# A change to a kernel

A Trainium2 kernel in raw Bass for eight cores. Each change is traced through the code before it is run; then its result is given, and at the end why.

## The inputs

From the reference program:

~~~python
kernel_name = 'mk_recurrent_d1_jaxref_4096_5c5c5e'
def setup_inputs(seed: int = 0):
    np.random.seed(seed)
    _w = jnp.asarray
    def _L0_attn_setup():
        import jax, jax.numpy as jnp
        import numpy as np
        BLOCK_H = 32
        BLOCK_W = 32
        N_FEAT = 4096
        K_FEAT = 4096
        key = jax.random.key(seed)
        k1, k2, k3 = jax.random.split(key, 3)
        data = jax.random.normal(k1, (4, 1024, K_FEAT), dtype=jnp.float32)
        weight = jax.random.normal(k2, (N_FEAT, K_FEAT), dtype=jnp.float32) * 0.02
        nb, kb = (N_FEAT // BLOCK_H, K_FEAT // BLOCK_W)
        block_pattern = jax.random.randint(k3, (nb, kb), 0, 2, dtype=jnp.int32)
        mask = jnp.repeat(jnp.repeat(block_pattern, BLOCK_H, axis=0), BLOCK_W, axis=1)
        return {'data': data, 'weight': weight, 'mask': mask}
    _L0_attn_in = _L0_attn_setup()
    def _L0_ffn_setup():
        import jax, jax.numpy as jnp
        import numpy as np
        HIDDEN = 4096
        INTER = 11008
        B, S = (2, 1024)
        key = jax.random.key(seed)
        ks = jax.random.split(key, 7)
        x = jax.random.normal(ks[0], (B, S, HIDDEN), dtype=jnp.float32)
        w_gate = jax.random.randint(ks[1], (INTER, HIDDEN), -127, 128, dtype=jnp.int32)
        w_up = jax.random.randint(ks[2], (INTER, HIDDEN), -127, 128, dtype=jnp.int32)
        w_down = jax.random.randint(ks[3], (HIDDEN, INTER), -127, 128, dtype=jnp.int32)
        s_gate = jax.random.uniform(ks[4], (INTER,), dtype=jnp.float32) * 0.02 + 0.001
        s_up = jax.random.uniform(ks[5], (INTER,), dtype=jnp.float32) * 0.02 + 0.001
        s_down = jax.random.uniform(ks[6], (HIDDEN,), dtype=jnp.float32) * 0.02 + 0.001
        return {'x': x, 'w_gate': w_gate, 's_gate': s_gate, 'w_up': w_up, 's_up': s_up, 'w_down': w_down, 's_down': s_down}
    _L0_ffn_in = _L0_ffn_setup()
    _d = {
        "L0_attn_data": _L0_attn_in["data"],
        "L0_attn_weight": _L0_attn_in["weight"],
        "L0_attn_mask": _L0_attn_in["mask"],
        "L0_ffn_w_gate": _L0_ffn_in["w_gate"],
        "L0_ffn_s_gate": _L0_ffn_in["s_gate"],
        "L0_ffn_w_up": _L0_ffn_in["w_up"],
        "L0_ffn_s_up": _L0_ffn_in["s_up"],
        "L0_ffn_w_down": _L0_ffn_in["w_down"],
        "L0_ffn_s_down": _L0_ffn_in["s_down"],
    }
    _x0 = _d["L0_attn_data"]
    _d["L0_attn_data"] = jax.random.normal(jax.random.fold_in(jax.random.key(seed), 1), (4, 2048, 4096), dtype=_x0.dtype)
    del _x0
    return _d
~~~

## The kernel

This version passes the check below.

~~~python
import numpy as np
import ml_dtypes
from contextlib import ExitStack
import concourse.bass as bass
import concourse.mybir as mybir
from concourse.bass_utils import run_bass_kernel_spmd
F32 = mybir.dt.float32
F16 = mybir.dt.float16
BF16 = mybir.dt.bfloat16
I32 = mybir.dt.int32
AF = mybir.ActivationFunctionType
ALU = mybir.AluOpType
AX = mybir.AxisListType
NCORES = 8
T = 1024
D = 4096
NI = 11008
NPR = 43
EPS = 1e-5
NA, NC = 2 * NPR, 16
UC, UD = NA, NA + NC
KCH = (15, 14, 14)
KOF = (0, 15, 29)
NU = UD + 48
BANK = (0, 1, 2, 0, 1, 2, 3)
SPROD = (0, 1, 2, 5, 6)
SIN = ((0, 1, 1), (2, 3, 1), (2, 1, 1), (3, 1, -1), (0, 2, -1))
TTS = (0, 4, 1, 5, 2, 6, 3, 7)
def kind(n):
    if n < UC:
        return "u" if n % 2 else "g"
    return "c" if n < UD else "d"
def npass(n):
    return (n - UD) // 16
def nks(n):
    return KCH[npass(n)] if n >= UD else 16
def build_nc():
    nc = bass.Bass("TRN2", target_bir_lowering=False)
    din = lambda n, s, d: nc.dram_tensor(n, s, d, kind="ExternalInput").ap()
    d_x = din("x", [T, D], F32)
    d_xT = din("xT", [16, 128, 2048], F32)
    d_hwt = din("hwt", [16, 4, 128, 2048], F32)
    d_mask = din("mask", [D, D], I32)
    d_hwg = din("hwg", [NPR, 4, 128, 2048], I32)
    d_hwu = din("hwu", [NPR, 4, 128, 2048], I32)
    d_hwd = [din(f"hwd{c}", [16, 4, 128, KCH[c] * 128], I32) for c in range(3)]
    d_sg = din("sgc", [128, NA], F32)
    d_su = din("suc", [128, NA], F32)
    d_sd = din("sdc", [128, 32], F32)
    d_e32 = din("e32f", [128, D], BF16)
    d_gm4 = din("gmat4", [128, 4], F32)
    d_idn = din("identh", [128, 128], F16)
    d_out = nc.dram_tensor("outT", [16, 128, 2048], F32, kind="ExternalOutput").ap()
    d_h = nc.dram_tensor("hcd", [7, 128, NPR * 512], BF16, kind="Internal").ap()
    d_s = nc.dram_tensor("sTd", [16, 128, 2048], BF16, kind="Internal").ap()
    d_pt = nc.dram_tensor("ptd", [16, 128, 2048], F32, kind="Internal").ap()
    with ExitStack() as top:
        sem = lambda n: top.enter_context(nc.semaphore(n))
        sems = lambda n, k: [sem(f"{n}{i}") for i in range(k)]
        cst_ld = sems("cst_ld", 5)
        x_ld = sems("x_ld", 6)
        sqv, rst, agg, nrm_a, nrm_p = sem("sqv"), sem("rst"), sem("agg"), sem("nrm_a"), sem("nrm_p")
        bns, rcp = sem("bns"), sem("rcp")
        ptr, xcp, xcmb = sem("ptr"), sem("xcp"), sem("xcmb")
        w_ld = sems("w_ld", 8)
        s_ok, prod, cp = sem("s_ok"), sem("prod"), sem("cp")
        q1, r1, q2, r2 = sem("q1"), sem("r1"), sem("q2"), sem("r2")
        t11, o11, t22, o22 = sem("t11"), sem("o11"), sem("t22"), sem("o22")
        sil_ok, hs, cmb, hc_st = sem("sil_ok"), sem("hs"), sem("cmb"), sem("hc_st")
        mk_ld = sems("mk_ld", 2)
        mred, mmm, mth, mex, mcp, e32_ld = (sem("mred"), sem("mmm"), sem("mth"), sem("mex"),
                                            sem("mcp"), sem("e32_ld"))
        wt_ld = sems("wt_ld", 3)
        wm, cc, s_st = sem("wm"), sem("cc"), sem("s_st")
        hx_ld = sems("hx_ld", 7)
        dcp, d21, d12 = sem("dcp"), sem("d21"), sem("d12")
        o_st = sems("o_st", 2)
        pt_ld, st_ld, xt_ld = sem("pt_ld"), sem("st_ld"), sem("xt_ld")
        gsl, fmul, fadd = sem("gsl"), sem("fmul"), sem("fadd")
        base = (nc.sbuf_base + 63) // 64 * 64
        at = lambda n, s, d, o: nc.alloc_sbuf_tensor_at(n, s, d, offset=base + o)
        K = 1024
        X = [at(f"X{i}", [128, 8192], F16, 16 * K * i) for i in range(7)]
        H = [at(f"H{i}", [128, 8192], BF16, 16 * K * i) for i in range(7)]
        f0 = 112 * K
        raw = [at(f"raw{i}", [128, 2048], BF16, f0 + 4 * K * i) for i in range(4)]
        f0 += 16 * K
        sg_c = at("sg_c", [128, NA], F32, f0)
        su_c = at("su_c", [128, NA], F32, f0 + 352)
        sd_c = at("sd_c", [128, 32], F32, f0 + 704)
        gm4 = at("gm4", [128, 4], F32, f0 + 832)
        idn = at("idn", [128, 128], F16, f0 + 864)
        bmf = at("bmf", [128, 128], BF16, f0 + 1120)
        red = [at(f"red{i}", [128, 128], F32, f0 + 1376 + 512 * i) for i in range(2)]
        bst = [at(f"bst{i}", [128, 48], F32, f0 + 2400 + 192 * i) for i in range(2)]
        mv = at("mv", [128, 16], F32, f0 + 2784)
        sqt = at("sqt", [128, 8], F32, f0 + 2848)
        rstd = at("rstd", [128, 8], F32, f0 + 2880)
        nmr = at("nmr", [128, 8], F32, f0 + 2912)
        epsc = at("epsc", [128, 1], F32, f0 + 2944)
        u0 = f0 + 3 * K
        xs = [at(f"xs{i}", [128, D], F32, u0 + o * K) for i, o in enumerate((16, 32, 0))]
        xn = [at(f"xn{i}", [128, D], F16, u0 + (48 + 8 * i) * K) for i in range(2)]
        tm12 = at("tm12", [128, 2048], F16, u0 + 64 * K)
        tm21 = at("tm21", [128, 2048], F16, u0 + 68 * K)
        S = [at(f"S{i}", [128, 2048], BF16, u0 + 4 * K * i) for i in range(4)]
        raw += [at(f"raw{4 + i}", [128, 2048], BF16, u0 + (16 + 4 * i) * K) for i in range(4)]
        m2, m5, m1 = [at(n, [128, 512], F32, u0 + o * K) for n, o in (("m2", 32), ("m5", 34), ("m1", 36))]
        C11 = at("C11", [128, 512], F32, u0 + 38 * K)
        C22 = at("C22", [128, 512], F32, u0 + 40 * K)
        st = at("st", [128, 2048], BF16, u0 + 38 * K)
        mk = [at(f"mk{i}", [128, 1024], I32, u0 + (42 + 4 * i) * K) for i in range(2)]
        e32 = at("e32", [128, D], BF16, u0 + 42 * K)
        me = at("me", [128, 4096], BF16, u0 + 50 * K)
        sil = at("sil", [128, 2048], F32, u0 + 58 * K)
        hc = at("hc", [128, 7 * 512], BF16, u0 + 66 * K)
        hb = at("hb", [128, 1024], BF16, u0 + 73 * K)
        wts = [at(f"wts{i}", [128, 2048], F32, u0 + o * K) for i, o in enumerate((42, 58, 66))]
        ot = [at(f"ot{i}", [128, 2048], F32, u0 + o * K) for i, o in enumerate((42, 58))]
        pt = at("pt", [128, 2048], F32, u0 + 50 * K)
        xt = at("xt", [128, 2048], F32, u0 + 66 * K)
        bk = [nc.alloc_psum_tensor(f"bk{i}", [128, 512], F32) for i in range(8)]
        trb = [b.bitcast(F16) for b in bk]
        def bank(n, s):
            return bk[(4 * n + s) % 7]
        def slot(n, b):
            return (4 * n + b) % 8
        def w_cnt(n, b):
            return 16 * sum(1 for m in range(n % 2, n + 1, 2) if kind(m) != "c")
        def x4(t, j):
            return t[:, :].rearrange("p (k t) -> p k t", t=512)[:, :, j * 128:(j + 1) * 128]
        def k16(t):
            return t[:, :].rearrange("p (k t) -> p k t", t=128)
        WT_SLOT = [0] * 4 + [(i + 1) % 3 for i in range(60)]
        WT_USE = [sum(1 for j in range(i + 1) if WT_SLOT[j] == WT_SLOT[i]) for i in range(64)]
        WT_PREV = [max([j for j in range(i) if WT_SLOT[j] == WT_SLOT[i]], default=None) for i in range(64)]
        with nc.Block("all") as blk:
            @blk.sync
            def _(sy):
                def xload(tt):
                    for h in range(2):
                        if tt >= 3:
                            sy.wait_ge(nrm_p if h else nrm_a, tt - 2)
                        sy.dma_start(xs[tt % 3][:, h * 2048:(h + 1) * 2048],
                                     d_x[TTS[tt] * 128:(TTS[tt] + 1) * 128, h * 2048:(h + 1) * 2048]
                                     ).then_inc(x_ld[2 * (tt % 3) + h], 16)
                xload(0)
                for i, (t, d) in enumerate([(idn, d_idn), (sg_c, d_sg), (su_c, d_su), (sd_c, d_sd),
                                            (gm4, d_gm4)]):
                    sy.dma_start(t[:, :], d).then_inc(cst_ld[i], 16)
                for tt in range(1, 8):
                    xload(tt)
                sy.wait_ge(nrm_a, 8)
                sy.wait_ge(nrm_p, 8)
                sy.wait_ge(ptr, 32)
                for c in range(128):
                    if c >= 2:
                        sy.wait_ge(mred, c - 1)
                    sy.dma_start(mk[c % 2][:, :],
                                 d_mask[(c // 4) * 128:(c // 4 + 1) * 128, (c % 4) * 1024:(c % 4 + 1) * 1024]
                                 ).then_inc(mk_ld[c % 2], 16)
                sy.wait_ge(mred, 128)
                sy.dma_start(e32[:, :], d_e32).then_inc(e32_ld, 16)
                for i in range(64):
                    if i == 0:
                        sy.wait_ge(mex, 8)
                    elif WT_PREV[i] is not None:
                        sy.wait_ge(wm, WT_PREV[i] + 1)
                    else:
                        sy.wait_ge(hs, 4 * NPR)
                        sy.wait_ge(cmb, 5 * NPR)
                        sy.wait_ge(hc_st, 16 * NPR)
                    sy.dma_start(wts[WT_SLOT[i]][:, :], d_hwt[i // 4, i % 4]
                                 ).then_inc(wt_ld[WT_SLOT[i]], 16)
                sy.wait_ge(hc_st, 16 * NPR)
                def hload(c, i):
                    sy.wait_ge(prod, 7 * (UD + 16 * c - 1) + i + 1)
                    sy.dma_start(H[i][:, 0:KCH[c] * 512],
                                 d_h[i, :, KOF[c] * 512:(KOF[c] + KCH[c]) * 512]).then_inc(hx_ld[i], 16)
                def pload(n):
                    v = (n - UD) % 16
                    first = n == UD + 16
                    if first:
                        sy.wait_ge(wm, 64)
                    else:
                        sy.wait_ge(d12, n - UD - 16)
                        sy.wait_ge(r2, n - UD - 16)
                    p = n - 16
                    sy.wait_ge(o_st[p % 2], 16 * ((p - UD) // 2 + 1))
                    sy.dma_start(pt[:, :], d_pt[v]).then_inc(pt_ld, 16)
                def sxload(n):
                    v = (n - UD) % 16
                    if n == UD + 32:
                        sy.wait_ge(s_st, 16 * 16)
                        sy.wait_ge(wm, 64)
                    else:
                        sy.wait_ge(fadd, 2 * (n - UD - 32))
                    sy.dma_start(st[:, :], d_s[v]).then_inc(st_ld, 16)
                    sy.dma_start(xt[:, :], d_xT[v]).then_inc(xt_ld, 16)
                for i in range(7):
                    hload(0, i)
                for c in (1, 2):
                    for i in range(5):
                        hload(c, i)
                    pload(UD + 16 * c)
                    for i in (5, 6):
                        hload(c, i)
                    for v in range(16):
                        if c == 2:
                            sxload(UD + 32 + v)
                        if v < 15:
                            pload(UD + 16 * c + v + 1)
                for i in range(2):
                    sy.wait_ge(o_st[i], 16 * 24)
            @blk.gpsimd
            def _(gp):
                def wload(n):
                    for b in range(4):
                        if n in (0, 1):
                            if n == 1:
                                gp.wait_ge(nrm_a, 7)
                                gp.wait_ge(nrm_p, 7)
                        else:
                            m = n - 2
                            gp.wait_ge(s_ok, 5 * m + (5, 4, 5, 4)[b])
                            if b in (1, 2):
                                gp.wait_ge(prod, 7 * m + (0, 4, 5)[b])
                        k = nks(n) * 128
                        if kind(n) == "d":
                            src = d_hwd[npass(n)][(n - UD) % 16, b]
                        else:
                            src = (d_hwg if kind(n) == "g" else d_hwu)[n // 2, b]
                        gp.dma_start(raw[slot(n, b)][:, 0:k], src).then_inc(w_ld[slot(n, b)], 16)
                for tt in range(8):
                    gp.wait_ge(rcp, tt + 1)
                    gp.wait_ge(x_ld[2 * (tt % 3) + 1], 16 * (tt // 3 + 1))
                    if tt >= 2:
                        gp.wait_ge(ptr, 4 * (tt - 2) + 4)
                    gp.tensor_scalar(xn[tt % 2][:, 2048:], xs[tt % 3][:, 2048:], mv[:, 2 * tt:2 * tt + 1],
                                     rstd[:, tt:tt + 1], ALU.subtract, ALU.mult).then_inc(nrm_p, 1)
                    if tt == 5:
                        wload(0)
                for n in range(1, NU):
                    if kind(n) != "c":
                        wload(n)
            @blk.tensor
            def _(te):
                te.wait_ge(cst_ld[0], 16)
                for tt in range(8):
                    for k in range(4):
                        te.wait_ge(nrm_p if k >= 2 else nrm_a, tt + 1)
                        if tt >= 2:
                            te.wait_ge(xcp, 4 * (tt - 2) + k + 1)
                        for c in range(8):
                            ins = te.transpose(trb[4 * (tt % 2) + k][:, c * 128:(c + 1) * 128],
                                               xn[tt % 2][:, (8 * k + c) * 128:(8 * k + c + 1) * 128],
                                               idn[:, :])
                        ins.then_inc(ptr, 1)
                te.wait_ge(cst_ld[4], 16)
                for n in range(NU):
                    kd = kind(n)
                    nk = nks(n)
                    for i in range(7):
                        if i in SPROD:
                            o = 5 * n + SPROD.index(i)
                            te.wait_ge(s_ok, o + 1)
                            A = S[o % 4]
                        else:
                            b = 1 if i == 3 else 2
                            if kd == "c":
                                te.wait_ge(wm, 4 * (n - UC) + b + 1)
                            else:
                                te.wait_ge(w_ld[slot(n, b)], w_cnt(n, b))
                            A = raw[slot(n, b)]
                        if n == 0:
                            if i < 2:
                                te.wait_ge(xcp, (26, 32)[i])
                            else:
                                te.wait_ge(xcmb, 15 + (0, 0, 2, 1, 3, 5, 4)[i])
                        if kd == "d" and (n - UD) % 16 == 0:
                            te.wait_ge(hx_ld[i], 16 * (npass(n) + 1))
                        B = H[i] if kd == "d" else X[i]
                        s = BANK[i]
                        if i in (0, 1, 2, 6):
                            e = 4 * n + s - 7
                            if e >= 0:
                                te.wait_ge(o22 if e % 4 in (1, 3) else o11, e // 4 + 1)
                        else:
                            te.wait_ge(cp, 3 * n + i - 2)
                        for k in range(nk):
                            ins = te.matmul(bank(n, s)[:, :], A[:, k * 128:(k + 1) * 128],
                                            B[:, k * 512:(k + 1) * 512],
                                            start=(k == 0 and i in (0, 1, 2, 6)), stop=(k == nk - 1),
                                            skip_group_check=True)
                        ins.then_inc(prod, 1)
                        if i == 0 and n < 2 * 40:
                            pr = n // 2
                            if kd == "u" and pr < 32:
                                te.wait_ge(mred, 4 * pr + 4)
                                if pr >= 1:
                                    te.wait_ge(mth, pr)
                                te.matmul(bk[7][:, 0:4], red[pr % 2][:, :], gm4[:, :],
                                          start=True, stop=True).then_inc(mmm, 1)
                            if kd == "g" and pr >= 32:
                                e = pr - 32
                                te.wait_ge(e32_ld, 16)
                                te.wait_ge(mth, 32)
                                if e >= 1:
                                    te.wait_ge(mcp, e)
                                for k in range(4):
                                    kt = 4 * e + k
                                    ins = te.matmul(bk[7][:, k * 128:(k + 1) * 128],
                                                    e32[:, kt * 128:(kt + 1) * 128], bmf[:, :],
                                                    start=True, stop=True, skip_group_check=True)
                                ins.then_inc(mex, 1)
            @blk.scalar
            def _(sc):
                def copies(tt):
                    jp, th = tt // 2, tt % 2
                    j = TTS[tt] % 4
                    for k in range(4):
                        sc.wait_ge(ptr, 4 * tt + k + 1)
                        if th == 0:
                            dst = x4(X[0], j)[:, 8 * k:8 * k + 8, :] if k < 2 else k16(tm21)[:, 8 * k - 16:8 * k - 8, :]
                        else:
                            dst = k16(tm12)[:, 8 * k:8 * k + 8, :] if k < 2 else x4(X[1], j)[:, 8 * k - 16:8 * k - 8, :]
                        if jp >= 1 and (th == 0) == (k >= 2):
                            sc.wait_ge(xcmb, 5 * jp)
                        sc.activation(dst, trb[4 * th + k][:, :].rearrange("p (k t) -> p k t", t=128),
                                      AF.Copy).then_inc(xcp, 1)
                for tt in range(8):
                    sc.wait_ge(agg, tt + 1)
                    sc.activation(sqt[:, tt:tt + 1], mv[:, 2 * tt + 1:2 * tt + 2], AF.Sqrt,
                                  bias=epsc[:, 0:1]).then_inc(sqv, 1)
                    sc.wait_ge(rst, tt + 1)
                    sc.wait_ge(x_ld[2 * (tt % 3)], 16 * (tt // 3 + 1))
                    if tt >= 2:
                        sc.wait_ge(ptr, 4 * (tt - 2) + 2)
                    sc.activation(xn[tt % 2][:, 0:2048], xs[tt % 3][:, 0:2048], AF.Identity,
                                  bias=nmr[:, tt:tt + 1], scale=rstd[:, tt:tt + 1]).then_inc(nrm_a, 1)
                    if tt >= 1:
                        copies(tt - 1)
                copies(7)
                sc.wait_ge(xcmb, 20)
                for n in range(NU):
                    kd = kind(n)
                    v = (n - UD) % 16
                    ps = npass(n) if kd == "d" else -1
                    sc.wait_ge(prod, 7 * n + 1)
                    if n >= 1:
                        sc.wait_ge(o11, n)
                    sc.activation(m2[:, :], bank(n, 0)[:, :], AF.Copy).then_inc(cp, 1)
                    if kd in "gc" and n >= 2 and n <= UC:
                        pr = n // 2 - 1
                        sc.wait_ge(cmb, 5 * pr + 5)
                        sc.dma_start(d_h[:, :, pr * 512:(pr + 1) * 512].rearrange("i p t -> p i t"),
                                     hc[:, :].rearrange("p (i t) -> p i t", i=7)).then_inc(hc_st, 16)
                    if n > UC and n <= UD:
                        sc.wait_ge(cc, 2 * (n - UC))
                        sc.wait_ge(o22, n)
                        sc.dma_start(d_s[n - 1 - UC], st[:, :]).then_inc(s_st, 16)
                    if n > UD and n <= UD + 32:
                        sc.wait_ge(o22, n)
                        if n <= UD + 16:
                            sc.wait_ge(dcp, 2 * (n - UD))
                        sc.dma_start(d_pt[(n - 1 - UD) % 16], ot[(n - 1) % 2][:, :]
                                     ).then_inc(o_st[(n - 1) % 2], 16)
                    sc.wait_ge(prod, 7 * n + 2)
                    sc.activation(m5[:, :], bank(n, 1)[:, :], AF.Copy).then_inc(cp, 1)
                    sc.wait_ge(prod, 7 * n + 3)
                    if n >= 1:
                        sc.wait_ge(o22, n)
                    sc.activation(m1[:, :], bank(n, 2)[:, :], AF.Copy).then_inc(cp, 1)
                    if kd == "g":
                        pr = n // 2
                        col = sg_c[:, 2 * pr:2 * pr + 1], sg_c[:, 2 * pr + 1:2 * pr + 2]
                        if 32 <= pr < 40:
                            e = pr - 32
                            sc.wait_ge(mex, e + 1)
                            sc.activation(
                                me[:, :].rearrange("p (n k b) -> p k n b", n=32, k=32)[:, 4 * e:4 * e + 4],
                                bk[7][:, :].rearrange("p (k n b) -> p k n b", k=4, n=32),
                                AF.Copy).then_inc(mcp, 1)
                        if n == 0:
                            sc.wait_ge(cst_ld[1], 16)
                        sc.wait_ge(prod, 7 * n + 4)
                        if pr >= 1:
                            sc.wait_ge(hs, 4 * pr)
                        sc.activation(sil[:, 1024:1536], bank(n, 0)[:, :], AF.Silu, scale=col[1]
                                      ).then_inc(sil_ok, 1)
                        sc.wait_ge(prod, 7 * n + 5)
                        sc.activation(sil[:, 512:1024], bank(n, 1)[:, :], AF.Silu, scale=col[0]
                                      ).then_inc(sil_ok, 1)
                        sc.wait_ge(o11, n + 1)
                        sc.activation(sil[:, 0:512], C11[:, :], AF.Silu, scale=col[0]).then_inc(sil_ok, 1)
                        sc.wait_ge(o22, n + 1)
                        sc.activation(sil[:, 1536:2048], C22[:, :], AF.Silu, scale=col[1]).then_inc(sil_ok, 1)
                    if kd == "c":
                        sc.wait_ge(prod, 7 * n + 4)
                        if n > UC:
                            sc.wait_ge(s_st, 16 * (n - UC))
                        else:
                            sc.wait_ge(hs, 4 * NPR)
                        sc.activation(st[:, 1024:1536], bank(n, 0)[:, :], AF.Copy).then_inc(cc, 1)
                        sc.wait_ge(prod, 7 * n + 5)
                        sc.activation(st[:, 512:1024], bank(n, 1)[:, :], AF.Copy).then_inc(cc, 1)
                    if ps == 0:
                        sc.wait_ge(prod, 7 * n + 4)
                        if n >= UD + 2:
                            sc.wait_ge(o_st[n % 2], 16 * ((n - UD) // 2))
                        else:
                            sc.wait_ge(wm, 64)
                        sc.activation(ot[n % 2][:, 1024:1536], bank(n, 0)[:, :], AF.Copy).then_inc(dcp, 1)
                        sc.wait_ge(prod, 7 * n + 5)
                        sc.activation(ot[n % 2][:, 512:1024], bank(n, 1)[:, :], AF.Copy).then_inc(dcp, 1)
                    if ps == 2:
                        col = sd_c[:, 2 * v:2 * v + 1], sd_c[:, 2 * v + 1:2 * v + 2]
                        o = ot[n % 2]
                        sc.wait_ge(d21, n - UD - 15)
                        sc.activation(o[:, 1024:1536], o[:, 1024:1536], AF.Silu, scale=col[1]).then_inc(gsl, 1)
                        sc.wait_ge(d12, n - UD - 15)
                        sc.activation(o[:, 512:1024], o[:, 512:1024], AF.Silu, scale=col[0]).then_inc(gsl, 1)
                        sc.wait_ge(o11, n + 1)
                        sc.activation(o[:, 0:512], o[:, 0:512], AF.Silu, scale=col[0]).then_inc(gsl, 1)
                        if v >= 1:
                            sc.wait_ge(fadd, 2 * v)
                            sc.dma_start(d_out[v - 1], ot[(n - 1) % 2][:, :]).then_inc(o_st[(n - 1) % 2], 16)
                        sc.wait_ge(o22, n + 1)
                        sc.activation(o[:, 1536:2048], o[:, 1536:2048], AF.Silu, scale=col[1]).then_inc(gsl, 1)
                sc.wait_ge(fadd, 32)
                sc.dma_start(d_out[15], ot[(NU - 1) % 2][:, :]).then_inc(o_st[(NU - 1) % 2], 16)
            @blk.vector
            def _(ve):
                ve.memset(epsc[:, :], EPS).then_inc(bns, 1)
                def stats(tt):
                    for g in range(8):
                        if g % 4 == 0:
                            ve.wait_ge(x_ld[2 * (tt % 3) + g // 4], 16 * (tt // 3 + 1))
                        ve.bn_stats(bst[tt % 2][:, 6 * g:6 * g + 6],
                                    xs[tt % 3][:, g * 512:(g + 1) * 512]).then_inc(bns, 1)
                    ve.wait_ge(bns, 1 + 8 * (tt + 1))
                    ve.bn_aggr(mv[:, 2 * tt:2 * tt + 2], bst[tt % 2][:, :]).then_inc(agg, 1)
                def rs(tt):
                    ve.wait_ge(sqv, tt + 1)
                    ve.reciprocal(rstd[:, tt:tt + 1], sqt[:, tt:tt + 1]).then_inc(rcp, 1)
                    ve.wait_ge(rcp, tt + 1)
                    ve.scalar_tensor_tensor(nmr[:, tt:tt + 1], mv[:, 2 * tt:2 * tt + 1], -1.0,
                                            rstd[:, tt:tt + 1], ALU.mult, ALU.mult).then_inc(rst, 1)
                def xcombos(tt):
                    j = TTS[tt] % 4
                    ve.wait_ge(xcp, 4 * tt + 4)
                    if tt % 2 == 0:
                        ve.tensor_tensor(x4(X[3], j), k16(tm21), x4(X[0], j), ALU.subtract).then_inc(xcmb, 1)
                    else:
                        ve.tensor_tensor(x4(X[2], j), x4(X[0], j), x4(X[1], j), ALU.add).then_inc(xcmb, 1)
                        ve.tensor_tensor(x4(X[4], j), k16(tm12), x4(X[1], j), ALU.subtract).then_inc(xcmb, 1)
                        ve.tensor_tensor(x4(X[6], j), x4(X[0], j), k16(tm12), ALU.add).then_inc(xcmb, 1)
                        ve.tensor_tensor(x4(X[5], j), k16(tm21), x4(X[1], j), ALU.add).then_inc(xcmb, 1)
                for tt in range(8):
                    stats(tt)
                    if tt >= 2:
                        xcombos(tt - 2)
                    rs(tt)
                xcombos(6)
                xcombos(7)
                def ssum(n, j):
                    if n >= NU:
                        return
                    b0, b1, sg = SIN[j]
                    for b in (b0, b1):
                        if kind(n) == "c":
                            ve.wait_ge(wm, 4 * (n - UC) + b + 1)
                        else:
                            ve.wait_ge(w_ld[slot(n, b)], w_cnt(n, b))
                    o = 5 * n + j
                    if o >= 4:
                        ve.wait_ge(prod, 7 * ((o - 4) // 5) + SPROD[(o - 4) % 5] + 1)
                    else:
                        ve.wait_ge(nrm_a, 8)
                        ve.wait_ge(nrm_p, 8)
                    k = nks(n) * 128
                    ve.tensor_tensor(S[o % 4][:, 0:k], raw[slot(n, b0)][:, 0:k], raw[slot(n, b1)][:, 0:k],
                                     ALU.add if sg > 0 else ALU.subtract).then_inc(s_ok, 1)
                def maskw(n, b):
                    i = 4 * (n - UC) + b
                    ve.wait_ge(wt_ld[WT_SLOT[i]], 16 * WT_USE[i])
                    ve.wait_ge(mcp, 8)
                    m = n - 2
                    ve.wait_ge(s_ok, 5 * m + (5, 4, 5, 4)[b])
                    if b in (1, 2):
                        ve.wait_ge(prod, 7 * m + (0, 4, 5)[b])
                    nt = 2 * (n - UC) + (1, 1, 0, 0)[b]
                    half = (0, 1, 0, 1)[b]
                    mb = bass.AP(me.ap().tensor, nt * 128 + half * 64, [[4096, 128], [1, 64], [0, 32]])
                    ve.tensor_tensor(raw[slot(n, b)][:, :].rearrange("p (a c) -> p a c", c=32),
                                     wts[WT_SLOT[i]][:, :].rearrange("p (a c) -> p a c", c=32),
                                     mb, ALU.mult).then_inc(wm, 1)
                def mreduce(c):
                    ve.wait_ge(mk_ld[c % 2], 16 * (c // 2 + 1))
                    if c >= 8:
                        ve.wait_ge(mmm, c // 4 - 1)
                    ve.tensor_reduce(red[(c // 4) % 2][:, (c % 4) * 32:(c % 4 + 1) * 32],
                                     mk[c % 2][:, :].rearrange("p (s e) -> p s e", e=32),
                                     AX.X, ALU.add).then_inc(mred, 1)
                def fin_mul(n):
                    o = ot[n % 2]
                    w = n - UD - 32
                    ve.wait_ge(gsl, 4 * w + 4)
                    ve.wait_ge(st_ld, 16 * (w + 1))
                    for h in range(2):
                        ve.tensor_tensor(o[:, h * 1024:(h + 1) * 1024], o[:, h * 1024:(h + 1) * 1024],
                                         st[:, h * 1024:(h + 1) * 1024], ALU.mult).then_inc(fmul, 1)
                def fin_add(n):
                    o = ot[n % 2]
                    w = n - UD - 32
                    ve.wait_ge(xt_ld, 16 * (w + 1))
                    for h in range(2):
                        ve.wait_ge(fmul, 2 * w + h + 1)
                        ve.tensor_tensor(o[:, h * 1024:(h + 1) * 1024], o[:, h * 1024:(h + 1) * 1024],
                                         xt[:, h * 1024:(h + 1) * 1024], ALU.add).then_inc(fadd, 1)
                for j in range(4):
                    ssum(0, j)
                for n in range(NU):
                    kd = kind(n)
                    pr = n // 2
                    ps = npass(n) if kd == "d" else -1
                    nxc = UC <= n + 1 < UD
                    o = ot[n % 2]
                    ssum(n, 4)
                    if nxc and n >= UC:
                        maskw(n + 1, 0)
                    if n == UC - 1:
                        maskw(UC, 2)
                    if nxc and n >= UC:
                        maskw(n + 1, 1)
                    ssum(n + 1, 0)
                    ve.wait_ge(cp, 3 * n + 2)
                    ve.tensor_tensor(m2[:, :], m2[:, :], m5[:, :], ALU.add).then_inc(q1, 1)
                    if nxc and n >= UC:
                        maskw(n + 1, 2)
                    if nxc:
                        maskw(n + 1, 3)
                    ssum(n + 1, 1)
                    ve.wait_ge(cp, 3 * n + 3)
                    ve.wait_ge(q1, n + 1)
                    ve.tensor_tensor(m1[:, :], m1[:, :], m2[:, :], ALU.subtract).then_inc(r1, 1)
                    if ps >= 1:
                        w = n - UD - 15
                        ve.wait_ge(pt_ld, 16 * w)
                        ve.wait_ge(r1, n + 1)
                        ve.tensor_tensor(m2[:, :], m2[:, :], pt[:, 0:512], ALU.subtract).then_inc(q2, 1)
                        ve.tensor_tensor(m1[:, :], m1[:, :], pt[:, 1536:2048], ALU.add).then_inc(r2, 1)
                    if kd == "g" and pr < 32:
                        mreduce(4 * pr)
                        mreduce(4 * pr + 1)
                    if kd == "u":
                        if pr < 32:
                            ve.wait_ge(mmm, pr + 1)
                            ve.tensor_scalar(bmf[:, 4 * pr:4 * pr + 4], bk[7][:, 0:4], 0.0, None,
                                             ALU.is_gt).then_inc(mth, 1)
                        if n == 1:
                            ve.wait_ge(cst_ld[2], 16)
                        ve.wait_ge(prod, 7 * n + 4)
                        ve.wait_ge(sil_ok, 4 * pr + 1)
                        if pr >= 1:
                            ve.wait_ge(cmb, 5 * pr)
                        ve.scalar_tensor_tensor(hb[:, 0:512], bank(n, 0)[:, :], su_c[:, 2 * pr + 1:2 * pr + 2],
                                                sil[:, 1024:1536], ALU.mult, ALU.mult).then_inc(hs, 1)
                    if ps >= 1:
                        ve.wait_ge(prod, 7 * n + 4)
                        ve.wait_ge(o_st[n % 2], 16 * ((n - UD) // 2))
                        ve.tensor_tensor(o[:, 1024:1536], bank(n, 0)[:, :], pt[:, 1024:1536],
                                         ALU.add).then_inc(d21, 1)
                    if ps == 2 and n > UD + 32:
                        fin_mul(n - 1)
                    if n == UC - 2:
                        maskw(UC, 0)
                    if kd == "g" and pr < 32:
                        mreduce(4 * pr + 2)
                        mreduce(4 * pr + 3)
                    if kd == "u":
                        ve.wait_ge(prod, 7 * n + 5)
                        ve.wait_ge(sil_ok, 4 * pr + 2)
                        ve.scalar_tensor_tensor(hb[:, 512:1024], bank(n, 1)[:, :], su_c[:, 2 * pr:2 * pr + 1],
                                                sil[:, 512:1024], ALU.mult, ALU.mult).then_inc(hs, 1)
                    if ps >= 1:
                        ve.wait_ge(prod, 7 * n + 5)
                        ve.tensor_tensor(o[:, 512:1024], bank(n, 1)[:, :], pt[:, 512:1024],
                                         ALU.add).then_inc(d12, 1)
                    if ps == 2 and n > UD + 32:
                        fin_add(n - 1)
                    ve.wait_ge(prod, 7 * n + 6)
                    ve.wait_ge(q1, n + 1)
                    if ps >= 1:
                        ve.wait_ge(q2, n - UD - 15)
                    ve.tensor_tensor(m2[:, :], bank(n, 2)[:, :], m2[:, :], ALU.subtract).then_inc(t11, 1)
                    if kd == "g":
                        ve.wait_ge(sil_ok, 4 * pr + 2)
                        dst = C11[:, :]
                    if kd == "u":
                        ve.wait_ge(sil_ok, 4 * pr + 4)
                        dst = C11[:, :]
                    if kd == "c":
                        ve.wait_ge(cc, 2 * (n - UC) + 2)
                        dst = st[:, 0:512]
                    if kd == "d":
                        if ps == 0:
                            ve.wait_ge(dcp, 2 * (n - UD) + 2)
                        dst = o[:, 0:512]
                    ve.wait_ge(t11, n + 1)
                    ve.tensor_tensor(dst, m2[:, :], bank(n, 0)[:, :], ALU.add).then_inc(o11, 1)
                    ssum(n + 1, 2)
                    if kd == "u":
                        ve.wait_ge(o11, n + 1)
                        if pr >= 1:
                            ve.wait_ge(hc_st, 16 * pr)
                        ve.scalar_tensor_tensor(hc[:, 0:512], C11[:, :], su_c[:, 2 * pr:2 * pr + 1],
                                                sil[:, 0:512], ALU.mult, ALU.mult).then_inc(hs, 1)
                        ve.wait_ge(hs, 4 * pr + 3)
                        ve.tensor_tensor(hc[:, 3072:3584], hc[:, 0:512], hb[:, 512:1024],
                                         ALU.add).then_inc(cmb, 1)
                        ve.tensor_tensor(hc[:, 1536:2048], hb[:, 0:512], hc[:, 0:512],
                                         ALU.subtract).then_inc(cmb, 1)
                    if n == UC - 2:
                        maskw(UC, 1)
                    ve.wait_ge(prod, 7 * n + 7)
                    ve.wait_ge(r1, n + 1)
                    if ps >= 1:
                        ve.wait_ge(r2, n - UD - 15)
                    ve.tensor_tensor(m1[:, :], bank(n, 3)[:, :], m1[:, :], ALU.add).then_inc(t22, 1)
                    dst = {"g": C22[:, :], "u": C22[:, :], "c": st[:, 1536:2048], "d": o[:, 1536:2048]}[kd]
                    ve.wait_ge(t22, n + 1)
                    ve.tensor_tensor(dst, m1[:, :], bank(n, 1)[:, :], ALU.add).then_inc(o22, 1)
                    ssum(n + 1, 3)
                    if kd == "u":
                        ve.wait_ge(o22, n + 1)
                        ve.scalar_tensor_tensor(hc[:, 512:1024], C22[:, :], su_c[:, 2 * pr + 1:2 * pr + 2],
                                                sil[:, 1536:2048], ALU.mult, ALU.mult).then_inc(hs, 1)
                        ve.wait_ge(hs, 4 * pr + 4)
                        ve.tensor_tensor(hc[:, 1024:1536], hc[:, 0:512], hc[:, 512:1024],
                                         ALU.add).then_inc(cmb, 1)
                        ve.tensor_tensor(hc[:, 2048:2560], hb[:, 512:1024], hc[:, 512:1024],
                                         ALU.subtract).then_inc(cmb, 1)
                        ve.tensor_tensor(hc[:, 2560:3072], hb[:, 0:512], hc[:, 512:1024],
                                         ALU.add).then_inc(cmb, 1)
                fin_mul(NU - 1)
                fin_add(NU - 1)
    nc.finalize()
    return nc
_NC_CACHE = None
def kernel(L0_attn_data, L0_attn_weight, L0_attn_mask, L0_ffn_w_gate, L0_ffn_s_gate,
           L0_ffn_w_up, L0_ffn_s_up, L0_ffn_w_down, L0_ffn_s_down):
    global _NC_CACHE
    asc = np.ascontiguousarray
    x2 = np.asarray(L0_attn_data, dtype=np.float32).reshape(NCORES * T, D)
    w = np.asarray(L0_attn_weight, dtype=np.float32)
    mask = asc(np.asarray(L0_attn_mask, dtype=np.int32))
    wg = np.asarray(L0_ffn_w_gate, dtype=np.int32)
    wu = np.asarray(L0_ffn_w_up, dtype=np.int32)
    wd = np.asarray(L0_ffn_w_down, dtype=np.int32)
    sg = np.asarray(L0_ffn_s_gate, dtype=np.float32)
    su = np.asarray(L0_ffn_s_up, dtype=np.float32)
    sd = np.asarray(L0_ffn_s_down, dtype=np.float32)
    def blocks(a):
        n = a.shape[0] // 256
        b = a.reshape(n, 2, 128, 2, 16, 128).transpose(0, 1, 3, 5, 4, 2)
        return asc(np.stack([b[:, 1, 0], b[:, 1, 1], b[:, 0, 0], b[:, 0, 1]], 1).reshape(n, 4, 128, 2048))
    wdr = wd.reshape(16, 2, 128, NPR, 2, 128)
    def dblocks(c):
        b = wdr[:, :, :, KOF[c]:KOF[c] + KCH[c]].transpose(0, 1, 4, 5, 3, 2)
        return asc(np.stack([b[:, 1, 0], b[:, 1, 1], b[:, 0, 0], b[:, 0, 1]], 1).reshape(16, 4, 128, KCH[c] * 128))
    c = np.arange(D)
    p = np.arange(128)[:, None]
    shared = dict(hwt=blocks(w), mask=mask, hwg=blocks(wg), hwu=blocks(wu),
                  hwd0=dblocks(0), hwd1=dblocks(1), hwd2=dblocks(2),
                  sgc=asc(sg.reshape(NA, 128).T), suc=asc(su.reshape(NA, 128).T),
                  sdc=asc(sd.reshape(32, 128).T),
                  e32f=(c // 32 == p).astype(ml_dtypes.bfloat16),
                  gmat4=(np.arange(4) == p // 32).astype(np.float32),
                  identh=np.eye(128, dtype=np.float16))
    in_maps = []
    for ci in range(NCORES):
        xc = asc(x2[ci * T:(ci + 1) * T])
        xT = asc(xc.T.reshape(16, 2, 128, 1024).transpose(0, 2, 1, 3).reshape(16, 128, 2048))
        in_maps.append(dict(x=xc, xT=xT, **shared))
    if _NC_CACHE is None:
        _NC_CACHE = build_nc()
    res = run_bass_kernel_spmd(_NC_CACHE, in_maps, core_ids=list(range(NCORES)))
    out = np.concatenate([np.asarray(r["outT"]).reshape(16, 128, 2, 1024).transpose(0, 2, 1, 3).reshape(D, T).T
                          for r in res.results], axis=0)
    return asc(out.reshape(4, 2048, D).astype(np.float32))
~~~

## The check

Each version is built for the chip and then run in the instruction-level simulator with its race detector on. The run must end, and the outputs must be finite and agree with the reference within bounds. A version can fail by a data race, a semaphore race, a deadlock, NaN or inf, wrong values, a read of memory that it has not written, or a refusal by the build. The simulator fills memory that was never written with NaN and refuses most reads of bytes that still belong to an earlier tile.

## Change 1, to the kernel above

~~~diff
--- before.py
+++ after.py
@@ -59,7 +59,7 @@
         sems = lambda n, k: [sem(f"{n}{i}") for i in range(k)]
         cst_ld = sems("cst_ld", 5)
         x_ld = sems("x_ld", 6)
-        sqv, rst, agg, nrm_a, nrm_p = sem("sqv"), sem("rst"), sem("agg"), sem("nrm_a"), sem("nrm_p")
+        rst, agg, nrm_a, nrm_p = sem("rst"), sem("agg"), sem("nrm_a"), sem("nrm_p")
         bns, rcp = sem("bns"), sem("rcp")
         ptr, xcp, xcmb = sem("ptr"), sem("xcp"), sem("xcmb")
         w_ld = sems("w_ld", 8)
@@ -94,10 +94,8 @@
         red = [at(f"red{i}", [128, 128], F32, f0 + 1376 + 512 * i) for i in range(2)]
         bst = [at(f"bst{i}", [128, 48], F32, f0 + 2400 + 192 * i) for i in range(2)]
         mv = at("mv", [128, 16], F32, f0 + 2784)
-        sqt = at("sqt", [128, 8], F32, f0 + 2848)
         rstd = at("rstd", [128, 8], F32, f0 + 2880)
         nmr = at("nmr", [128, 8], F32, f0 + 2912)
-        epsc = at("epsc", [128, 1], F32, f0 + 2944)
         u0 = f0 + 3 * K
         xs = [at(f"xs{i}", [128, D], F32, u0 + o * K) for i, o in enumerate((16, 32, 0))]
         xn = [at(f"xn{i}", [128, D], F16, u0 + (48 + 8 * i) * K) for i in range(2)]
@@ -140,7 +138,9 @@
                 def xload(tt):
                     for h in range(2):
                         if tt >= 3:
-                            sy.wait_ge(nrm_p if h else nrm_a, tt - 2)
+                            sy.wait_ge(nrm_a, 2 * (tt - 3) + h + 1)
+                            if h:
+                                sy.wait_ge(nrm_p, tt - 2)
                         sy.dma_start(xs[tt % 3][:, h * 2048:(h + 1) * 2048],
                                      d_x[TTS[tt] * 128:(TTS[tt] + 1) * 128, h * 2048:(h + 1) * 2048]
                                      ).then_inc(x_ld[2 * (tt % 3) + h], 16)
@@ -150,7 +150,7 @@
                     sy.dma_start(t[:, :], d).then_inc(cst_ld[i], 16)
                 for tt in range(1, 8):
                     xload(tt)
-                sy.wait_ge(nrm_a, 8)
+                sy.wait_ge(nrm_a, 16)
                 sy.wait_ge(nrm_p, 8)
                 sy.wait_ge(ptr, 32)
                 for c in range(128):
@@ -218,7 +218,7 @@
                     for b in range(4):
                         if n in (0, 1):
                             if n == 1:
-                                gp.wait_ge(nrm_a, 7)
+                                gp.wait_ge(nrm_a, 14)
                                 gp.wait_ge(nrm_p, 7)
                         else:
                             m = n - 2
@@ -232,11 +232,16 @@
                             src = (d_hwg if kind(n) == "g" else d_hwu)[n // 2, b]
                         gp.dma_start(raw[slot(n, b)][:, 0:k], src).then_inc(w_ld[slot(n, b)], 16)
                 for tt in range(8):
+                    gp.wait_ge(agg, tt + 1)
+                    gp.tensor_scalar(rstd[:, tt:tt + 1], mv[:, 2 * tt + 1:2 * tt + 2], EPS, -0.5,
+                                     ALU.add, ALU.pow).then_inc(rcp, 1)
                     gp.wait_ge(rcp, tt + 1)
+                    gp.tensor_scalar(nmr[:, tt:tt + 1], mv[:, 2 * tt:2 * tt + 1], rstd[:, tt:tt + 1], -1.0,
+                                     ALU.mult, ALU.mult).then_inc(rst, 1)
                     gp.wait_ge(x_ld[2 * (tt % 3) + 1], 16 * (tt // 3 + 1))
                     if tt >= 2:
                         gp.wait_ge(ptr, 4 * (tt - 2) + 4)
-                    gp.tensor_scalar(xn[tt % 2][:, 2048:], xs[tt % 3][:, 2048:], mv[:, 2 * tt:2 * tt + 1],
+                    gp.tensor_scalar(xn[tt % 2][:, 3072:], xs[tt % 3][:, 3072:], mv[:, 2 * tt:2 * tt + 1],
                                      rstd[:, tt:tt + 1], ALU.subtract, ALU.mult).then_inc(nrm_p, 1)
                     if tt == 5:
                         wload(0)
@@ -248,7 +253,10 @@
                 te.wait_ge(cst_ld[0], 16)
                 for tt in range(8):
                     for k in range(4):
-                        te.wait_ge(nrm_p if k >= 2 else nrm_a, tt + 1)
+                        if k == 3:
+                            te.wait_ge(nrm_p, tt + 1)
+                        else:
+                            te.wait_ge(nrm_a, 2 * tt + (1, 1, 2)[k])
                         if tt >= 2:
                             te.wait_ge(xcp, 4 * (tt - 2) + k + 1)
                         for c in range(8):
@@ -329,15 +337,13 @@
                         sc.activation(dst, trb[4 * th + k][:, :].rearrange("p (k t) -> p k t", t=128),
                                       AF.Copy).then_inc(xcp, 1)
                 for tt in range(8):
-                    sc.wait_ge(agg, tt + 1)
-                    sc.activation(sqt[:, tt:tt + 1], mv[:, 2 * tt + 1:2 * tt + 2], AF.Sqrt,
-                                  bias=epsc[:, 0:1]).then_inc(sqv, 1)
                     sc.wait_ge(rst, tt + 1)
-                    sc.wait_ge(x_ld[2 * (tt % 3)], 16 * (tt // 3 + 1))
-                    if tt >= 2:
-                        sc.wait_ge(ptr, 4 * (tt - 2) + 2)
-                    sc.activation(xn[tt % 2][:, 0:2048], xs[tt % 3][:, 0:2048], AF.Identity,
-                                  bias=nmr[:, tt:tt + 1], scale=rstd[:, tt:tt + 1]).then_inc(nrm_a, 1)
+                    for lo, hi in ((0, 2048), (2048, 3072)):
+                        sc.wait_ge(x_ld[2 * (tt % 3) + lo // 2048], 16 * (tt // 3 + 1))
+                        if tt >= 2:
+                            sc.wait_ge(ptr, 4 * (tt - 2) + hi // 1024)
+                        sc.activation(xn[tt % 2][:, lo:hi], xs[tt % 3][:, lo:hi], AF.Identity,
+                                      bias=nmr[:, tt:tt + 1], scale=rstd[:, tt:tt + 1]).then_inc(nrm_a, 1)
                     if tt >= 1:
                         copies(tt - 1)
                 copies(7)
@@ -431,21 +437,14 @@
                 sc.dma_start(d_out[15], ot[(NU - 1) % 2][:, :]).then_inc(o_st[(NU - 1) % 2], 16)
             @blk.vector
             def _(ve):
-                ve.memset(epsc[:, :], EPS).then_inc(bns, 1)
                 def stats(tt):
                     for g in range(8):
                         if g % 4 == 0:
                             ve.wait_ge(x_ld[2 * (tt % 3) + g // 4], 16 * (tt // 3 + 1))
                         ve.bn_stats(bst[tt % 2][:, 6 * g:6 * g + 6],
                                     xs[tt % 3][:, g * 512:(g + 1) * 512]).then_inc(bns, 1)
-                    ve.wait_ge(bns, 1 + 8 * (tt + 1))
+                    ve.wait_ge(bns, 8 * (tt + 1))
                     ve.bn_aggr(mv[:, 2 * tt:2 * tt + 2], bst[tt % 2][:, :]).then_inc(agg, 1)
-                def rs(tt):
-                    ve.wait_ge(sqv, tt + 1)
-                    ve.reciprocal(rstd[:, tt:tt + 1], sqt[:, tt:tt + 1]).then_inc(rcp, 1)
-                    ve.wait_ge(rcp, tt + 1)
-                    ve.scalar_tensor_tensor(nmr[:, tt:tt + 1], mv[:, 2 * tt:2 * tt + 1], -1.0,
-                                            rstd[:, tt:tt + 1], ALU.mult, ALU.mult).then_inc(rst, 1)
                 def xcombos(tt):
                     j = TTS[tt] % 4
                     ve.wait_ge(xcp, 4 * tt + 4)
@@ -460,7 +459,6 @@
                     stats(tt)
                     if tt >= 2:
                         xcombos(tt - 2)
-                    rs(tt)
                 xcombos(6)
                 xcombos(7)
                 def ssum(n, j):
@@ -476,7 +474,7 @@
                     if o >= 4:
                         ve.wait_ge(prod, 7 * ((o - 4) // 5) + SPROD[(o - 4) % 5] + 1)
                     else:
-                        ve.wait_ge(nrm_a, 8)
+                        ve.wait_ge(nrm_a, 16)
                         ve.wait_ge(nrm_p, 8)
                     k = nks(n) * 128
                     ve.tensor_tensor(S[o % 4][:, 0:k], raw[slot(n, b0)][:, 0:k], raw[slot(n, b1)][:, 0:k],
~~~

### Trace

1. Hunks in the diff's order.
 - Semaphore list: `sqv` goes.
 - SBUF: `sqt` and `epsc` go; no other offset moves.
 - `xload`: half 0 waits on `nrm_a` at 2(tt-3)+1, half 1 on `nrm_a` at 2(tt-3)+2 and on `nrm_p` at tt-2.
 - Sync, before the mask loads: `nrm_a` 8 becomes 16.
 - `wload(1)`: `nrm_a` 7 becomes 14.
 - GpSimd loop: two added `tensor_scalar`s write `rstd` (inc `rcp`) and `nmr` (inc `rst`); the xn part shrinks to columns 3072 and up.
 - Tensor: k = 3 waits on `nrm_p`, k = 0, 1, 2 on `nrm_a` at 2tt+1, 2tt+1, 2tt+2.
 - Scalar: the Sqrt goes; the normalisation becomes two ACTIVATEs, columns 0:2048 and 2048:3072, each incrementing `nrm_a`.
 - Vector: the `epsc` memset and `rs` go; `bns` target is 8(tt+1).
 - `ssum`: `nrm_a` 8 becomes 16.

2. Removed names. Does anything still use `sqv`, `sqt`, `epsc` or `rs`? `sqv` was waited on only inside `rs`; `sqt` was read only by the reciprocal; `epsc` only by the Sqrt bias; the call `rs(tt)` is gone from the loop. `bns` now receives only `bn_stats` increments, eight per tile: tt=0 waits for 8, tt=3 for 32, tt=7 for 64. The lost memset accounts for the old "1 +". No dangling reference remains.

3. Are the new GpSimd operands legal? `mv[:, 2*tt+1]`, `rstd` and `nmr` are fp32 `[128,1]` SBUF columns, and GpSimd is barred from PSUM, not from SBUF. The first op has two immediates, `EPS` and -0.5; the second a pointer scalar `rstd` and an immediate -1.0. Whether the GpSimd path accepts `ALU.pow` is something the Trainium skill does not say; nothing printed refuses it. Numerically, (var + EPS)^-0.5 matches the removed Sqrt plus reciprocal, with var near 1 for normal data, so no negative base. `nmr` = mean * rstd * -1, as before. This stays a small residual risk of a build refusal.

4. Order among the GpSimd ops. Does the `nmr` op see the fresh `rstd`? Between them stands `gp.wait_ge(rcp, tt + 1)`, and the only increment of `rcp` is the `rstd` op: values 1, 4, 8 at tt = 0, 3, 7. The Trainium skill's GPSIMD page warns that consecutive Pool instructions are no barrier between Q7 cores; the wait covers that, and partitions match anyway. The xn op reads `rstd` and `mv` after the same wait. `mv` comes from Vector's `bn_aggr`, covered by `gp.wait_ge(agg, tt + 1)`. Each tile has its own columns, so nothing is overwritten.

5. Scalar reads `nmr` and `rstd` after `sc.wait_ge(rst, tt + 1)`. Does `rst` also prove `rstd`? The `nmr` op issues only after `rcp` reached tt+1, so its completion implies the `rstd` write. That closes both operands.

6. xs reads. At tt=0 the first ACTIVATE waits on `x_ld[0]` at 16, the second on `x_ld[0 + 2048//2048]` = `x_ld[1]` at 16. At tt=4: `x_ld[2]` and `x_ld[3]` at 32. At tt=7 the same two at 48. GpSimd columns 3072: lie in half 1, and it waits on that half.

7. xs reloads. For tt=3 half 0: `nrm_a` >= 1, tile 0's first ACTIVATE, the sole normaliser of columns 0:2048 now. Half 1: `nrm_a` >= 2 and `nrm_p` >= 1, covering 2048:3072 and 3072:4096. For tt=7: half 0 needs 9, half 1 needs 10 and 5; tile 4 gives increments 9 and 10 and `nrm_p` 5. Vector's `bn_stats` reads are covered through `agg` -> `rcp` -> `rst` -> `nrm_a`. Could a reload lift `x_ld` before some wait is met? Each waiter finishes before the increment that permits the reload, so no.

8. xn contents and reuse. Transposes k cover columns 1024k to 1024k+1023: k = 0, 1 in the first ACTIVATE, k = 2 in the second, k = 3 from GpSimd. At tt=0 the waits are 1, 1, 2 and `nrm_p` 1; at tt=7 they are 15, 15, 16 and 8. On reuse, the ACTIVATEs wait on `ptr` at 4(tt-2)+2 and +3, since `hi // 1024` is 2 then 3; GpSimd waits for +4. At tt=2 that is 2, 3, 4: exactly the transposes reading each part.

9. Overlays. `raw4..7` sit on xs[0] (16K to 32K), last held by tile 6: `nrm_a` 14 and `nrm_p` 7 are exactly tile 6 done. S[0..3] sits on xs[2], and `ssum` waits for 16 and 8. `mk` covers parts of xs[1] and xn[0]; sync waits for 16, 8 and `ptr` 32. `m2` on xs[1] is written after `prod` 1, which follows `s_ok` 1, hence 16 and 8. No old count of `nrm_a` survives.

10. `rs` also took away Vector waits. Does `bst` lose an order? `bn_stats(2)` rewrites `bst[0]`, read by `bn_aggr(0)`; previously the `sqv` wait in `rs(0)` lay between. Now there is `ve.wait_ge(bns, 16)` inside `stats(1)`, met by `bn_stats` operations queued behind `bn_aggr(0)`. The Trainium skill's VectorE page says a next op does not start until the pipe empties, and its warning concerns a read after a write. With the `bns` wait for 16 met on a strict FIFO, the aggregator has consumed its input. The read of fresh `bst` still has its own `bns` wait.

11. Deadlock. Take a middle trip. Scalar at tt=3 needs `rst` 4, from GpSimd's tile 3, which needs `agg` 4 from Vector's `stats(3)`. Before that Vector ran `xcombos(0)`, needing `xcp` 4, from `copies(0)` in Scalar's trip 1. `stats(3)` needs xload(3), needing `nrm_a` 2 and `nrm_p` 1: past. Scalar then runs `copies(2)`, whose k >= 2 waits for `xcmb` 5, from `xcombos(1)` in Vector's trip 3, which needs `xcp` 8 from `copies(1)` in Scalar's trip 2. GpSimd at tt=3 waits `ptr` 8, needing `xcp` at nothing beyond earlier tiles. First trips: xloads 0 to 2 are unconditional, so `agg` 1 flows freely. Last: `stats(7)` needs tile 4 normalised; `xcombos(7)` needs `xcp` 32 from `copies(7)`. Every wait points backwards, and `wload(0)` at tt=5 is only a DMA issue.

12. Single sources: `nrm_a` comes only from Scalar, in queue order; `rcp` and `rst` only from GpSimd, each with a wait per trip. No wait can be met by a foreign increment.

13. Weighing. No fault was found. The riskiest new access is Scalar's use of `rstd` and `nmr` now written by GpSimd, closed by `sc.wait_ge(rst, tt + 1)` with `gp.wait_ge(rcp, tt + 1)` before it. What remains is acceptance of `pow` on GpSimd. The forecast is a pass.

Verdict before the run: it passes the check (chance of passing: 89 in 100).

### Result

The version was refused by the build.

~~~text
AssertionError: tensor_scalar on nc.gpsimd: op0=add and op1=pow must each be one of bypass, add, subtract, mult, max, min, is_equal, is_gt, is_ge, is_le, is_lt, the Pool engine's TENSOR_SCALAR op set (neuron-cc: NCC_IXCG966 "Instruction engine check failed (Pool)"; a bit-vector op pair is a Vector-engine-only form there, NCC_IBIR766). not_equal and the bit-vector ops run on nc.vector.tensor_scalar; divide, pow, mod and abs_max on neither engine's tensor_scalar
  line 685, in kernel: _NC_CACHE = build_nc()
  line 215, in build_nc: @blk.gpsimd
  line 236, in _: gp.tensor_scalar(rstd[:, tt:tt + 1], mv[:, 2 * tt + 1:2 * tt + 2], EPS, -0.5,
~~~

## Trying a fix

The build refuses the added `gp.tensor_scalar` that writes `rstd` from `mv` with op0 `ALU.add` and op1 `ALU.pow`. The message lists Pool's tensor_scalar ops, and `pow` is missing; it adds that `pow` and `divide` run on neither engine's tensor_scalar, so moving the line to Vector cures nothing. Step 3 left this as a risk. The added `nmr` op (mult, mult) and the xn op (subtract, mult) use listed ops only.

The repair must supply 1/sqrt(var + EPS) by supported operations. Scalar's Sqrt with bias `epsc` and Vector's `reciprocal` did so before, so they return, with `sqv`, `sqt`, the memset and its one `bns` count. The `nmr` op stays on GpSimd, waiting on `rcp`; the 2048:3072 split stays too.

~~~diff
--- before.py
+++ after.py
@@ -60,5 +60,5 @@
         cst_ld = sems("cst_ld", 5)
         x_ld = sems("x_ld", 6)
-        rst, agg, nrm_a, nrm_p = sem("rst"), sem("agg"), sem("nrm_a"), sem("nrm_p")
+        sqv, rst, agg, nrm_a, nrm_p = sem("sqv"), sem("rst"), sem("agg"), sem("nrm_a"), sem("nrm_p")
         bns, rcp = sem("bns"), sem("rcp")
         ptr, xcp, xcmb = sem("ptr"), sem("xcp"), sem("xcmb")
@@ -97,4 +97,6 @@
         rstd = at("rstd", [128, 8], F32, f0 + 2880)
         nmr = at("nmr", [128, 8], F32, f0 + 2912)
+        sqt = at("sqt", [128, 8], F32, f0 + 2848)
+        epsc = at("epsc", [128, 1], F32, f0 + 2944)
         u0 = f0 + 3 * K
         xs = [at(f"xs{i}", [128, D], F32, u0 + o * K) for i, o in enumerate((16, 32, 0))]
@@ -233,7 +235,4 @@
                         gp.dma_start(raw[slot(n, b)][:, 0:k], src).then_inc(w_ld[slot(n, b)], 16)
                 for tt in range(8):
-                    gp.wait_ge(agg, tt + 1)
-                    gp.tensor_scalar(rstd[:, tt:tt + 1], mv[:, 2 * tt + 1:2 * tt + 2], EPS, -0.5,
-                                     ALU.add, ALU.pow).then_inc(rcp, 1)
                     gp.wait_ge(rcp, tt + 1)
                     gp.tensor_scalar(nmr[:, tt:tt + 1], mv[:, 2 * tt:2 * tt + 1], rstd[:, tt:tt + 1], -1.0,
@@ -338,4 +337,7 @@
                                       AF.Copy).then_inc(xcp, 1)
                 for tt in range(8):
+                    sc.wait_ge(agg, tt + 1)
+                    sc.activation(sqt[:, tt:tt + 1], mv[:, 2 * tt + 1:2 * tt + 2], AF.Sqrt,
+                                  bias=epsc[:, 0:1]).then_inc(sqv, 1)
                     sc.wait_ge(rst, tt + 1)
                     for lo, hi in ((0, 2048), (2048, 3072)):
@@ -438,4 +440,5 @@
             @blk.vector
             def _(ve):
+                ve.memset(epsc[:, :], EPS).then_inc(bns, 1)
                 def stats(tt):
                     for g in range(8):
@@ -444,6 +447,9 @@
                         ve.bn_stats(bst[tt % 2][:, 6 * g:6 * g + 6],
                                     xs[tt % 3][:, g * 512:(g + 1) * 512]).then_inc(bns, 1)
-                    ve.wait_ge(bns, 8 * (tt + 1))
+                    ve.wait_ge(bns, 1 + 8 * (tt + 1))
                     ve.bn_aggr(mv[:, 2 * tt:2 * tt + 2], bst[tt % 2][:, :]).then_inc(agg, 1)
+                def rs(tt):
+                    ve.wait_ge(sqv, tt + 1)
+                    ve.reciprocal(rstd[:, tt:tt + 1], sqt[:, tt:tt + 1]).then_inc(rcp, 1)
                 def xcombos(tt):
                     j = TTS[tt] % 4
@@ -460,4 +466,5 @@
                     if tt >= 2:
                         xcombos(tt - 2)
+                    rs(tt)
                 xcombos(6)
                 xcombos(7)
~~~

No `pow` is left. `agg`, `sqv`, `rcp` and `rst` chain Vector, Scalar, Vector, GpSimd and Scalar, so `mv`, `rstd` and `nmr` are ordered for every reader, and the `sqv` wait again separates `bst` reuse. Each trip waits only on earlier trips or on this chain. `sqt` and `epsc` return to their free offsets. The main remaining risk is a fault in the split or in the `nmr` operation that the refusal hid; the recounted `nrm_a` targets look sound. Chance of passing: 92 in 100.

The patched version passed the check.

The run confirms that the build accepts the patched version and that its outputs agree; it was not run on a chip. The patch cures the fault but gives up computing `rstd` on GpSimd, bringing back Scalar's Sqrt and Vector's reciprocal; `nmr` and the column split stay. The forecast's "Each trip waits only on earlier trips or on this chain" is false: in Scalar's trip 3, `copies(2)` waits for `xcmb` 5 from Vector's same trip.

## Why change 1 failed

The rule comes from the build: each operation of a `tensor_scalar` must belong to the set of the engine that issues it, and this is tested while the program is built, so semaphore values and data play no part. Before the change nothing asked for a power: the root came from an ACTIVATE and its inverse from Vector's own reciprocal instruction, so no `tensor_scalar` on GpSimd had an operation outside the set.

On a chip. The build refuses this version, so no program exists and nothing reaches a chip.

The trace in hindsight. Step 3 reached the right instruction and asked the right question, then went on with "nothing printed refuses it" and left "a small residual risk". Absence of a printed refusal was taken as near acceptance, and the step's other legality test was of the operands' dtype, shape and memory. Step 13 named this risk again, yet called the `rstd`/`nmr` handover the riskiest access.

The printed code gave a warning, though not the rule. The passing kernel's only GpSimd `tensor_scalar` uses `ALU.subtract, ALU.mult`, no instruction in it uses `pow`, and it builds the reciprocal root from `AF.Sqrt` and `ve.reciprocal`. Someone who knows the Pool op set would have stopped at `ALU.pow`.

The recounted values in steps 4 to 9 hold. Step 10 gives only half of the VectorE page: the page adds that a next op which is not held starts earlier, so in that version the rewrite of `bst[0]` should be rested on the in-order queue and the `bns` wait for 16 in `stats(1)`, not on an emptied pipe. In the patched version the `sqv` wait in `rs(0)` lies between them again.

To carry over. When a change moves arithmetic to another engine or fuses it into one `tensor_scalar`, check each ALU op against the op set of that engine and that instruction; an op such as `pow` that no printed instruction of that form uses is an open risk of a build refusal.
